# A change to a kernel

A Trainium2 kernel in raw Bass for eight cores. Each change is traced through the code before it is run; then its result is given, and at the end why.

## The inputs

From the reference program:

~~~python
kernel_name = 'mk_seq_postln_d1_jaxref_1024_1dc81e'
def setup_inputs(seed: int = 0):
    np.random.seed(seed)
    _w = jnp.asarray
    def _L0_attn_setup():
        import jax, jax.numpy as jnp
        import numpy as np
        N_HEADS = 16
        CHUNK = 128
        def _phi(x):
            return jax.nn.elu(x) + 1.0
        key = jax.random.key(seed)
        ks = jax.random.split(key, 5)
        d = 1024
        scale = (2.0 / (d + d)) ** 0.5
        W = lambda k: jax.random.normal(k, (d, d), jnp.float32) * scale
        return {'x': jax.random.normal(ks[0], (4, 4096, d), jnp.float32), 'Wq': W(ks[1]), 'bq': jnp.zeros((d,), jnp.float32), 'Wk': W(ks[2]), 'bk': jnp.zeros((d,), jnp.float32), 'Wv': W(ks[3]), 'bv': jnp.zeros((d,), jnp.float32), 'Wo': W(ks[4]), 'bo': jnp.zeros((d,), jnp.float32)}
    _L0_attn_in = _L0_attn_setup()
    def _L0_ffn_setup():
        import jax, jax.numpy as jnp
        import numpy as np
        TOP_K = 2
        key = jax.random.key(seed)
        k1, k2, k3 = jax.random.split(key, 3)
        B, S, H, E = (4, 2048, 1024, 8)
        x = jax.random.normal(k1, (B, S, H), dtype=jnp.float32)
        gate_w = jax.random.normal(k2, (E, H), dtype=jnp.float32) / np.sqrt(H)
        gate_b = jnp.zeros((E,), dtype=jnp.float32)
        expert_w = jax.random.normal(k3, (E, H, H), dtype=jnp.float32) / np.sqrt(H)
        expert_b = jnp.zeros((E, H), dtype=jnp.float32)
        return {'x': x, 'gate_w': gate_w, 'gate_b': gate_b, 'expert_w': expert_w, 'expert_b': expert_b}
    _L0_ffn_in = _L0_ffn_setup()
    _d = {
        "L0_attn_x": _L0_attn_in["x"],
        "L0_attn_Wq": _L0_attn_in["Wq"],
        "L0_attn_bq": _L0_attn_in["bq"],
        "L0_attn_Wk": _L0_attn_in["Wk"],
        "L0_attn_bk": _L0_attn_in["bk"],
        "L0_attn_Wv": _L0_attn_in["Wv"],
        "L0_attn_bv": _L0_attn_in["bv"],
        "L0_attn_Wo": _L0_attn_in["Wo"],
        "L0_attn_bo": _L0_attn_in["bo"],
        "L0_ffn_gate_w": _L0_ffn_in["gate_w"],
        "L0_ffn_gate_b": _L0_ffn_in["gate_b"],
        "L0_ffn_expert_w": _L0_ffn_in["expert_w"],
        "L0_ffn_expert_b": _L0_ffn_in["expert_b"],
    }
    _x0 = _d["L0_attn_x"]
    _d["L0_attn_x"] = jax.random.normal(jax.random.fold_in(jax.random.key(seed), 1), (8, 4096, 1024), dtype=_x0.dtype)
    del _x0
    return _d
~~~

## The kernel

This version passes the check below. Parts that the changes do not touch are left out, as marked.

~~~python
import numpy as np
from contextlib import ExitStack
import concourse.bass as bass
import concourse.mybir as mybir
from concourse.bass_utils import run_bass_kernel_spmd
F32 = mybir.dt.float32
BF16 = mybir.dt.bfloat16
I32 = mybir.dt.int32
U32 = mybir.dt.uint32
AF = mybir.ActivationFunctionType
ALU = mybir.AluOpType
AX = mybir.AxisListType
S = 4096
DM = 1024
NE = 8
KB = 8
NCH = 32
NSC = 8
CAP = 4096
NROW = NE * CAP + 128
NT = 39
NDYN = 31
FW = 1048
F_TOK, F_POS, F_GATE = 1040, 1041, 1043
BW = 1040
OOB = 1 << 20
EPS = 1e-5
W_AT = 16512
ORDER = [0, 1, 2, 4, 5, 6, 3, 7]
C_TRI, C_IOTA, C_B16, C_B32, C_P, C_T1 = 0, 128, 144, 160, 176, 177
C_BQ, C_BK, C_BV, C_GB, C_GW, C_TOK = 178, 186, 194, 202, 210, 274
C_N = 306
class Streams:
    def __init__(self, nc, es):
        self.nc = nc
        self.es = es
        self.q = {k: [] for k in ("PE", "DVE", "ACT", "POOL", "SP")}
        self.sem = {}
        self.seen = {k: {} for k in self.q}
    def _sem(self, name):
        if name not in self.sem:
            self.sem[name] = [self.es.enter_context(self.nc.semaphore(name)), 0]
        return self.sem[name]
    def wait(self, eng, *toks):
        for tok in toks:
            if tok is None or tok[1] <= 0:
                continue
            name, val = tok
            if self.seen[eng].get(name, 0) >= val:
                continue
            self.seen[eng][name] = val
            h = self._sem(name)[0]
            self.q[eng].append(lambda e, h=h, v=val: e.wait_ge(h, v))
    def op(self, eng, fn, inc=None, k=1):
        if inc is None:
            self.q[eng].append(fn)
            return None
        s = self._sem(inc)
        s[1] += k
        h = s[0]
        self.q[eng].append(lambda e, fn=fn, h=h, k=k: fn(e).then_inc(h, k))
        return (inc, s[1])
    def last(self, name):
        return (name, self._sem(name)[1])
def build():
    nc = bass.Bass("TRN2", target_bir_lowering=False)
    ext = lambda n, sh, d=F32: nc.dram_tensor(n, sh, d, kind="ExternalInput").ap()
# ... lines 68 to 70 left out
    dew = ext("ew", [NE, 128, KB, DM])
    deb = ext("eb", [NE, DM])
    dbo = ext("bo", [128, DM])
    dcb = ext("cb", [128, C_N])
    dcc = ext("cc", [128, 256])
    dout = nc.dram_tensor("out", [S, DM], F32, kind="ExternalOutput").ap()
    drm = lambda n, sh, d: nc.dram_tensor(n, sh, d, kind="Internal").ap()
# ... lines 78 to 82 left out
    sb = lambda n, sh, d: es.enter_context(nc.sbuf_tensor(n, sh, d))
    W = [sb(f"W{k}", [128, 8 * DM], BF16) for k in range(KB)]
    wcol = lambda m, k, c0, n: W[k][:, m * DM + c0: m * DM + c0 + n]
    xt = [[wcol(4, k, j * 512, 512) for k in range(KB)] for j in range(2)]
    qt = [[wcol(5, f, j * 512, 512) for f in range(KB)] for j in range(2)]
    kt = [[wcol(6, f, j * 512, 512) for f in range(KB)] for j in range(2)]
    msc = [[wcol(7, 2 * j + hf, 0, 1024) for hf in range(2)] for j in range(2)]
    attn = [wcol(7, 4 + j, 0, 1024) for j in range(2)]
    attnT = [wcol(7, 6 + j, 0, 1024) for j in range(2)]
    AR = sb("AR", [128, 18120], F32)
    ar_at = [0]
    def area(n, d=F32):
        per = 1 if d == F32 else 2
        lo = ar_at[0] * per
        ar_at[0] += n // per
        return (AR[:] if d == F32 else AR[:].bitcast(d))[:, lo:lo + n]
    vext_t = area(8320, BF16)
    vext = lambda j, c: vext_t[:, j * 4160 + c * 1040: j * 4160 + (c + 1) * 1040]
    tmp = area(2048)
    x0c = [area(1024) for j in range(2)]
    ktm = [area(1024, BF16) for j in range(2)]
    x1b = [area(BW, BF16) for j in range(3)]
    x1T = [area(1024, BF16) for j in range(2)]
    cbc = area(1024)
    S_b = [area(1040, BF16) for j in range(2)]
    xf = [area(FW) for j in range(4)][::-1]
    padt = xf[3]
    ar_end = ar_at[0]
    ar_at[0] = 0
    NXT, NXF, NY = 6, 8, 4
    xTb = [area(1024, BF16) for j in range(NXT)]
    XF = [area(FW) for j in range(NXF)]
    Y = [area(1024) for j in range(NY)]
    xb = [area(1040, BF16) for j in range(2)]
    R = [XF[6 + j // 2].bitcast(BF16)[:, j % 2 * BW:(j % 2 + 1) * BW] for j in range(4)] + xb
    assert ar_end == 18120 and ar_at[0] <= ar_end - FW
    S_f = sb("S_f", [128, 520], F32)
    cb = sb("cbs", [128, C_N], F32)
    id_b = sb("id_b", [128, 128], BF16)
    stri_b = sb("stri_b", [128, 128], BF16)
    ones_b = sb("ones_b", [128, 128], BF16)
    gw_b = sb("gw_b", [128, 64], BF16)
    eb16 = sb("eb16", [16, 1024], BF16)
    tok_i = sb("tok_i", [128, 32], I32)
    acc16 = [sb(f"acc16{j}", [128, 16], BF16) for j in range(2)]
    lnst = [sb(f"lnst{j}", [128, 12], F32) for j in range(3)]
    mnv = [sb(f"mnv{j}", [128, 2], F32) for j in range(3)]
    rstd = [sb(f"rstd{j}", [128, 1], F32) for j in range(3)]
    nmr = [sb(f"nmr{j}", [128, 1], F32) for j in range(3)]
    epst = sb("epst", [128, 1], F32)
    nht = sb("nht", [128, 1], F32)
    rden = [sb(f"rden{j}", [128, 16], F32) for j in range(2)]
    lg = [sb(f"lg{j}", [128, 8], F32) for j in range(2)]
    ngm = [sb(f"ngm{j}", [128, 1], F32) for j in range(2)]
    eg = [sb(f"eg{j}", [128, 8], F32) for j in range(2)]
    sg = [sb(f"sg{j}", [128, 1], F32) for j in range(2)]
    rg = [sb(f"rg{j}", [128, 1], F32) for j in range(2)]
    t8 = [sb(f"t8{j}", [128, 8], F32) for j in range(2)]
    ix8 = [sb(f"ix8{j}", [128, 8], U32) for j in range(2)]
    ixf = [sb(f"ixf{j}", [128, 2], F32) for j in range(2)]
    oh = [sb(f"oh{j}", [128, 16], BF16) for j in range(2)]
    pr = [sb(f"pr{j}", [128, 16], F32) for j in range(2)]
    wT = [sb(f"wT{j}", [16, 128], BF16) for j in range(2)]
    st16 = lambda i: S_f[:, i * 16:(i + 1) * 16]
    st16i = lambda i: S_f[:].bitcast(I32)[:, i * 16:(i + 1) * 16]
    nf, cum, le, len_, pp, pidx = [st16(i) for i in range(6)]
    ni, nx, up, pad_i = [st16i(i) for i in range(6, 10)]
    ecol, scol = S_f[:, 160:162], S_f[:, 162:164]
    tab = S_f[:].bitcast(I32)[:, 164:168]
    PS = es.enter_context(nc.psum_tensor("PS", [128, 4096], F32))
    PSB = PS[:].bitcast(BF16)
    bank = lambda b, n=512: PS[:, b * 512: b * 512 + n]
    bankb = lambda b: PSB[:, b * 1024:(b + 1) * 1024]
    Q = Streams(nc, es)
    bfree = {b: [] for b in range(8)}
    ring = [0]
    def take():
        b = 4 + ring[0] % 4
        ring[0] += 1
        Q.wait("PE", *bfree[b])
        return b
    def dma(eng, sem, out, in_):
        return Q.op(eng, lambda e: e.dma_start(out, in_), inc=sem, k=16)
    limits = {}
    def limit(e, n):
        if n not in limits:
            r = e.alloc_register(f"limit{n}")
            e.reg_mov(r, n)
            limits[n] = r
        return limits[n]
    def scatter(sem, out, idx, in_, last):
        return Q.op("POOL", lambda e: e.indirect_dma_start(
            out=out, out_offset=bass.IndirectOffsetOnAxis(ap=idx, axis=0),
            in_=in_, in_offset=None, bounds_check=limit(e, last), oob_is_err=False),
            inc=sem, k=16)
    def gather(sem, out, in_, idx, last):
        return Q.op("POOL", lambda e: e.indirect_dma_start(
            out=out, out_offset=None, in_=in_,
            in_offset=bass.IndirectOffsetOnAxis(ap=idx, axis=0),
            bounds_check=limit(e, last), oob_is_err=False), inc=sem, k=16)
    v_cb = dma("SP", "dcb", cb[:], dcb)
    v_bo = dma("SP", "dbo", cbc, dbo)
    dma("POOL", "dcc", id_b[:], dcc[:, 0:128])
    v_cc = dma("POOL", "dcc", stri_b[:], dcc[:, 128:256])
    first = [None] * KB
    for k in range(KB):
        dma("POOL", f"dq{k}", xt[0][k], dxt[0, :, k, :])
        first[k] = dma("POOL", f"dq{k}", wcol(0, k, 0, DM), dw[0][:, k, :])
    xt_tok = {0: None}
    def load_xt(s, free):
        Q.wait("POOL", *free)
        j = s % 2
        for k in range(KB):
            xt_tok[s] = dma("POOL", f"dxt{j}", xt[j][k], dxt[s, :, k, :])
    load_xt(1, [])
    for k in range(KB):
        wk_tok = dma("POOL", "dk", wcol(1, k, 0, DM), dw[1][:, k, :])
    for k in range(KB):
        wv_tok = dma("POOL", "dv", wcol(2, k, 0, DM), dw[2][:, k, :])
    for k in range(KB):
        wo_tok = dma("POOL", "dwo", wcol(3, k, 0, DM), dw[3][:, k, :])
    dma("POOL", "deb", eb16[0:8, :], deb)
    v_eb = dma("POOL", "deb", eb16[8:16, :], deb)
    Q.op("DVE", lambda e: e.memset(vext_t, 1.0), inc="cdv")
    Q.op("DVE", lambda e: e.memset(S_f[:], 0.0), inc="cdv")
    Q.op("DVE", lambda e: e.memset(S_b[0], 0.0), inc="cdv")
    Q.op("DVE", lambda e: e.memset(S_b[1], 0.0), inc="cdv")
    Q.op("DVE", lambda e: e.memset(ones_b[:], 1.0), inc="cdv")
    Q.op("DVE", lambda e: e.memset(epst[:], EPS), inc="cdv")
    Q.op("DVE", lambda e: e.memset(nht[:], -0.5), inc="cdv")
    def make_pad(tile):
        v0 = Q.op("DVE", lambda e: e.memset(tile, 0.0), inc="cdv")
        Q.wait("DVE", v0)
        Q.op("DVE", lambda e: e.memset(tile.bitcast(I32)[:, 512:513], OOB), inc="cdv")
        return Q.op("DVE", lambda e: e.memset(
            tile.bitcast(I32)[:, F_TOK:F_TOK + 1], OOB), inc="cdv")
    v_pad = make_pad(padt)
    for j in range(3):
        v_pad = Q.op("DVE", lambda e, j=j: e.memset(x1b[j][:, 1024:BW], 0.0), inc="cdv")
        v_pad = Q.op("DVE", lambda e, j=j: e.memset(xf[j][:, 1024:FW], 0.0), inc="cdv")
    Q.wait("DVE", v_cb)
    Q.op("DVE", lambda e: e.tensor_copy(gw_b[:], cb[:, C_GW:C_GW + 64]), inc="cdv")
    Q.op("DVE", lambda e: e.tensor_copy(tok_i[:], cb[:, C_TOK:C_TOK + 32]), inc="cdv")
    v_const = Q.op("DVE", lambda e: e.tensor_copy(
        acc16[0][:], cb[:, C_B32:C_B32 + 16]), inc="cdv")
    v_bvb = Q.op("DVE", lambda e: e.tensor_copy(
        x1b[0][:, 0:1024].rearrange("p (k m) -> p k m", m=128),
        cb[:, C_BV:C_BV + 8].unsqueeze(2).broadcast_to([128, 8, 128])), inc="cdv")
    acc_tok = [v_const, None]
    Q.wait("ACT", v_cb)
    Q.wait("PE", v_const, v_cc)
    Q.wait("ACT", v_const)
    Q.wait("POOL", v_const)
    zb0 = padt.bitcast(BF16)[:, 0:BW]
    ini_tok = [None]
    def init_rows(e_i, after):
        r = slice(e_i * CAP, e_i * CAP + 128)
        Q.wait("SP", v_pad, after)
        dma("SP", "dini", xs[r, :], zb0)
        ini_tok[0] = dma("SP", "dini", xfd[r, :], padt)
        xf_free[3] = [ini_tok[0]]
    qt_tok = [[None] * KB, [None] * KB]
# ... lines 245 to 252 left out
    def unit_mm(s, u, b, k):
# ... lines 254 to 258 left out
        else:
            c, hh = (u - 16) // 2, u % 2
            lt = xt[j][k][:, c * 128:(c + 1) * 128]
            rh = wcol(2, k, hh * 512, 512)
        return Q.op("PE", lambda e: e.matmul(bank(b), lt, rh, start=(k == 0),
                                             stop=(k == KB - 1)),
                    inc="cpe" if k == KB - 1 else None)
    def unit_out(s, u, b, vpe):
        j = s % 2
        unit_done[(s, u)] = vpe
        if u < 16:
# ... lines 270 to 276 left out
            Q.wait("ACT", vpe, et_free[i])
            Q.op("ACT", lambda e: e.activation(e1, bank(b), AF.Exp, bias=bc), inc="cac")
            va = Q.op("ACT", lambda e: e.activation(e2, bank(b), AF.Relu, bias=bc),
                      inc="cac")
            bfree[b] = [va]
            Q.wait("DVE", va, *(qt_free, kt_free)[m][j])
            vd = Q.op("DVE", lambda e: e.scalar_tensor_tensor(
                dst, e1, 1.0, e2, ALU.min, ALU.add), inc="cdv")
            et_free[i] = vd
            (qt_tok, kt_tok)[m][j][f] = vd
        else:
            c, hh = (u - 16) // 2, u % 2
            dst = vext(j, c)[:, hh * 520:(hh + 1) * 520].rearrange(
                "p (h w) -> p h w", w=65)[:, :, 0:64]
            Q.wait("ACT", vpe, *v_free[j][c])
            va = Q.op("ACT", lambda e: e.activation(
                dst, bank(b).rearrange("p (h w) -> p h w", w=64), AF.Copy), inc="cac")
            bfree[b] = [va]
            v_tok[j][c][hh] = va
    def unit(s, u):
        b = take()
        Q.wait("PE", xt_tok[s])
        vpe = None
        for k in range(KB):
            vpe = unit_mm(s, u, b, k)
        unit_out(s, u, b, vpe)
# ... lines 303 to 309 left out
    for s, us, tok in ((1, range(0, 8), xt_tok[1]), (0, range(8, 16), wk_tok),
                       (0, range(16, 18), wv_tok)):
        Q.wait("PE", tok)
        for u in us:
# ... lines 314 to 317 left out
            unit_out(s, u, i, vpe)
    Id = id_b[:]
    ktm_tok, ktm_free = [None, None], [None, None]
    msc_tok, msc_free = [[None, None], [None, None]], [None, None]
# ... lines 322 to 339 left out
    def preset_x0(g):
        Q.wait("SP", *(et_free if own(g) else [x0_free[g % 2]]), c_tok[0])
        x0_set[g] = dma("SP", f"dc{g % 2 + 2 * own(g)}", x0b(g), cbc)
    def add_x0(g):
        Q.wait("POOL", x0_set[g])
        x0_add[g] = Q.op("POOL", lambda e: e.dma_start(
            x0b(g), dx[g * 128:(g + 1) * 128, :], accum_op=ALU.add),
            inc=f"dx{g % 2 + 2 * own(g)}", k=16)
    def stage_kt(g):
        p, c, j = (g // 4) % 2, g % 4, g % 2
        b = take()
        vpe = None
        for f in range(KB):
            Q.wait("PE", kt_tok[p][f])
            vpe = Q.op("PE", lambda e, f=f: e.transpose(
                bankb(b)[:, f * 128:(f + 1) * 128],
                kt[p][f][:, c * 128:(c + 1) * 128], Id),
                inc="cpe" if f == KB - 1 else None)
        Q.wait("DVE", vpe, ktm_free[j])
        ktm_tok[j] = Q.op("DVE", lambda e: e.tensor_copy(ktm[j], bankb(b)), inc="cdv")
        bfree[b] = [ktm_tok[j]]
    def stage_scores(g):
        p, c, j = (g // 4) % 2, g % 4, g % 2
        done = [None, None]
        for hf in range(2):
            Q.wait("PE", *bfree[2 * hf], *bfree[2 * hf + 1])
            for jj in range(4):
                f = hf * 4 + jj
                Q.wait("PE", qt_tok[p][f], kt_tok[p][f])
                for par in range(2):
                    r = slice(par * 64, par * 64 + 64)
                    cc = slice(c * 128, (c + 1) * 128)
                    o = PS[:, (2 * hf + par) * 512 + jj * 128:
                           (2 * hf + par) * 512 + (jj + 1) * 128]
# ... lines 374 to 378 left out
            msc_tok[j][hf] = Q.op("DVE", lambda e, hf=hf: e.tensor_tensor(
                msc[j][hf].rearrange("p (h w) -> p h w", w=128),
                PS[:, hf * 1024:(hf + 1) * 1024].rearrange("p (h w) -> p h w", w=128),
                cb[:, C_TRI:C_TRI + 128].unsqueeze(1).broadcast_to([128, 8, 128]),
                ALU.mult), inc="cdv")
# ... lines 384 to 422 left out
        vd = Q.op("DVE", lambda e: e.tensor_tensor(
            attn[j].rearrange("p (b h w) -> p b h w", h=4, w=64),
            num[:, :, :, 0:64],
            rden[j][:].rearrange("p (b h w) -> p b h w", h=4, w=1).broadcast_to(
                [128, 4, 4, 64]), ALU.mult), inc="cdv")
# ... lines 428 to 430 left out
    def stage_state(g):
# ... lines 432 to 434 left out
        vpe = None
        for hf in range(2):
            b = take()
            for jj in range(4):
                for par in range(2):
                    h = hf * 8 + 2 * jj + par
                    vpe = Q.op("PE", lambda e, b=b, jj=jj, par=par, h=h: e.matmul(
# ... lines 442 to 444 left out
                        inc="cpe" if (jj, par) == (3, 1) else None)
            sl = slice(hf * 260, hf * 260 + 260)
            Q.wait("DVE", vpe, sf_tok[hf], *(sb_tok[g - 1] if g > 0 else []))
            sf_tok[hf] = Q.op("DVE", lambda e, b=b, sl=sl: e.tensor_tensor(
                S_f[:, sl], bank(b, 260), S_f[:, sl], ALU.add), inc="cdv")
            bfree[b] = [sf_tok[hf]]
        ktm_free[j] = vpe
        v_free[p][c] = [vpe]
        out = []
        for par in range(2):
            r = slice(par * 64, par * 64 + 64)
            Q.wait("ACT", *sf_tok, sb_free[j])
            out.append(Q.op("ACT", lambda e, r=r, par=par: e.activation(
                S_b[j][r, :].rearrange("p (f w) -> p f w", w=130)[:, :, par * 65:par * 65 + 65],
                S_f[r, :].rearrange("p (f w) -> p f w", w=65), AF.Copy), inc="cac"))
        sb_tok[g] = out
    def stage_attnT(g):
# ... lines 462 to 464 left out
        vpe = None
        for f in range(KB):
            vpe = Q.op("PE", lambda e, f=f: e.transpose(
                bankb(b)[:, f * 128:(f + 1) * 128],
                attn[j][:, f * 128:(f + 1) * 128], Id),
                inc="cpe" if f == KB - 1 else None)
        attn_free[j] = vpe
        Q.wait("ACT", vpe, attnT_free[j])
        attnT_tok[j] = Q.op("ACT", lambda e: e.activation(attnT[j], bankb(b), AF.Copy),
                            inc="cac")
        bfree[b] = [attnT_tok[j]]
    def stage_oproj(g):
        j, x, y = g % 2, g % 4, g % 3
        Q.wait("PE", attnT_tok[j], wo_tok)
        vb = None
        for hh in range(2):
            b = take()
            vpe = None
            for k in range(KB):
                vpe = Q.op("PE", lambda e, b=b, k=k, hh=hh: e.matmul(
                    bank(b), attnT[j][:, k * 128:(k + 1) * 128],
                    wcol(3, k, hh * 512, 512),
                    start=(k == 0), stop=(k == KB - 1)),
                    inc="cpe" if k == KB - 1 else None)
            sl = slice(hh * 512, (hh + 1) * 512)
            Q.wait("DVE", vpe, x0_add[g], *xf_free[x])
            vr = Q.op("DVE", lambda e, b=b, sl=sl: e.tensor_tensor(
                xf[x][:, sl], bank(b), x0b(g)[:, sl], ALU.add), inc="cdv")
            bfree[b] = [vr]
            Q.wait("DVE", vr)
            vb = Q.op("DVE", lambda e, sl=sl, hh=hh: e.bn_stats(
                lnst[y][:, hh * 6:(hh + 1) * 6], xf[x][:, sl]), inc="cdv")
            x0_free[j] = vr
        attnT_free[j] = vpe
# ... lines 499 to 501 left out
        ve = Q.op("POOL", lambda e: e.tensor_tensor(
            rstd[y][:], mnv[y][:, 1:2], epst[:], ALU.add), inc="cpl")
        Q.wait("POOL", ve)
        vp = Q.op("POOL", lambda e: e.tensor_tensor(
            rstd[y][:], rstd[y][:], nht[:], ALU.pow), inc="cpl")
        Q.wait("POOL", vp)
        res_tok[g] = Q.op("POOL", lambda e: e.tensor_scalar(
            nmr[y][:], mnv[y][:, 0:1], rstd[y][:, 0:1], -1.0, ALU.mult, op1=ALU.mult),
            inc="cpl")
    def stage_ln(g):
        x, y, z = g % 4, g % 3, g % 3
        val = xf[x][:, 0:1024]
        Q.wait("ACT", res_tok[g], *x1b_free[z])
        x1b_tok[g] = Q.op("ACT", lambda e: e.activation(
            x1b[z][:, 0:1024], val, AF.Identity, bias=nmr[y][:, 0:1],
            scale=rstd[y][:, 0:1]), inc="cac")
        Q.wait("ACT", x1b_tok[g])
        ln_tok[g] = Q.op("ACT", lambda e: e.activation(
            val, val, AF.Identity, bias=nmr[y][:, 0:1], scale=rstd[y][:, 0:1]),
            inc="cac")
    def stage_x1T(g):
        x, j = g % 3, g % 2
        b = take()
        Q.wait("PE", x1b_tok[g])
        vpe = None
        for f in range(KB):
            vpe = Q.op("PE", lambda e, f=f: e.transpose(
                bankb(b)[:, f * 128:(f + 1) * 128],
                x1b[x][:, f * 128:(f + 1) * 128], Id),
                inc="cpe" if f == KB - 1 else None)
        x1b_free[x] = [vpe]
        Q.wait("ACT", vpe, x1T_free[j])
        x1T_tok[g] = Q.op("ACT", lambda e: e.activation(x1T[j], bankb(b), AF.Copy),
                          inc="cac")
        bfree[b] = [x1T_tok[g]]
    def stage_gate(g):
# ... lines 538 to 540 left out
        vpe = None
        for k in range(KB):
            vpe = Q.op("PE", lambda e, k=k: e.matmul(
                bank(b, 8), x1T[j][:, k * 128:(k + 1) * 128],
                gw_b[:, k * 8:(k + 1) * 8], start=(k == 0), stop=(k == KB - 1)),
                inc="cpe" if k == KB - 1 else None)
        x1T_free[j] = vpe
        Q.wait("DVE", vpe, *small_free[j])
        vl = Q.op("DVE", lambda e: e.tensor_tensor(
            lg[j][:], bank(b, 8), cb[:, C_GB:C_GB + 8], ALU.add), inc="cdv")
        bfree[b] = [vl]
        Q.wait("DVE", vl)
# ... lines 553 to 555 left out
        gate_tok[g] = Q.op("ACT", lambda e: e.activation(
            eg[j][:], lg[j][:], AF.Exp, bias=ngm[j][:, 0:1], accum_out=sg[j][:]),
            inc="cac")
    def stage_top2(g):
        j, x = g % 2, g % 4
# ... lines 561 to 565 left out
        vg = Q.op("DVE", lambda e: e.tensor_scalar(
            xf[x][:, F_GATE:F_GATE + 2], t8[j][:, 0:2], rg[j][:, 0:1], None, ALU.mult),
            inc="cdv")
        Q.wait("DVE", vi)
        vf = Q.op("DVE", lambda e: e.tensor_copy(ixf[j][:], ix8[j][:, 0:2]), inc="cdv")
        Q.wait("DVE", vf, *oh_free[j])
        vo = Q.op("DVE", lambda e: e.tensor_tensor(
            oh[j][:].rearrange("p (l e) -> p l e", e=8),
            cb[:, C_IOTA:C_IOTA + 16].rearrange("p (l e) -> p l e", e=8),
            ixf[j][:].unsqueeze(2).broadcast_to([128, 2, 8]), ALU.is_equal), inc="cdv")
        oh_tok[g] = vo
        Q.wait("DVE", vo)
        fac_tok[g] = Q.op("DVE", lambda e: e.tensor_tensor(
            xf[x][:, 1024:1040].rearrange("p (l e) -> p l e", e=8),
# ... lines 580 to 582 left out
    def stage_rank(g):
        j, x = g % 2, g % 4
        b = take()
        Q.wait("PE", oh_tok[g], acc_tok[j])
        Q.op("PE", lambda e: e.matmul(bank(b, 16), stri_b[:], oh[j][:],
                                      start=True, stop=False))
        vpe = Q.op("PE", lambda e: e.matmul(bank(b, 16), ones_b[:], acc16[j][:],
                                            start=False, stop=True), inc="cpe")
        Q.wait("DVE", acc_tok[j], oh_tok[g], acc_free[1 - j])
        acc_tok[1 - j] = Q.op("DVE", lambda e: e.tensor_tensor(
            acc16[1 - j][:], acc16[j][:], oh[j][:], ALU.add), inc="cdv")
        acc_free[j] = vpe
        Q.wait("DVE", vpe, meta_tok[g])
        vp = Q.op("DVE", lambda e: e.tensor_tensor(
            pr[j][:], bank(b, 16), oh[j][:], ALU.mult), inc="cdv")
        bfree[b] = [vp]
        oh_free[j] = [vpe]
        Q.wait("DVE", vp)
        vq = Q.op("DVE", lambda e: e.tensor_reduce(
            ixf[j][:], pr[j][:].rearrange("p (l e) -> p l e", e=8), AX.X, ALU.add),
            inc="cdv")
        Q.wait("DVE", vq)
        pos_tok[g] = Q.op("DVE", lambda e: e.tensor_copy(
            xf[x].bitcast(I32)[:, F_POS:F_POS + 2], ixf[j][:]), inc="cdv")
    def stage_meta(g):
        x, z = g % 4, g % 3
        Q.wait("POOL", *xf_free[x])
        Q.op("POOL", lambda e: e.tensor_copy(
            xf[x].bitcast(I32)[:, F_TOK:F_TOK + 1], tok_i[:, g:g + 1]), inc="cpl")
        Q.wait("POOL", *x1b_free[z])
        meta_tok[g] = Q.op("POOL", lambda e: e.tensor_copy(
            x1b[z].bitcast(I32)[:, 512:513], tok_i[:, g:g + 1]), inc="cpl")
    def stage_scatter(g):
        x, z = g % 4, g % 3
        xi = xf[x].bitcast(I32)
        Q.wait("POOL", ini_tok[0], pos_tok[g], x1b_tok[g], meta_tok[g])
        v1 = scatter(f"dsb{z}", xs, xi[:, F_POS + 1:F_POS + 2], x1b[z], NE * CAP - 1)
        Q.wait("POOL", ln_tok[g], fac_tok[g])
        v2 = scatter(f"dsf{x}", xfd, xi[:, F_POS:F_POS + 1], xf[x], NE * CAP - 1)
        x1b_free[z] = x1b_free[z] + [v1]
        xf_free[x] = [v1, v2]
    acc_free = [None, None]
    cast_n = [0]
    def cast_expert(n):
        for _ in range(n):
            i = cast_n[0]
            if i >= NE * KB:
                return
            cast_n[0] += 1
            e_i, k = i // KB, i % KB
            dma("POOL", "des", escr[e_i, :, k * 1024:(k + 1) * 1024], dew[e_i, :, k, :])
    c_tok = [None]
    def make_c():
        Q.wait("PE", v_bvb, wo_tok)
        Q.wait("DVE", v_bo)
        vd = None
        for hh in range(2):
            b = take()
            for k in range(KB):
                vpe = Q.op("PE", lambda e, b=b, k=k, hh=hh: e.matmul(
                    bank(b), x1b[0][:, k * 128:(k + 1) * 128],
                    wcol(3, k, hh * 512, 512),
                    start=(k == 0), stop=(k == KB - 1)),
                    inc="cpe" if k == KB - 1 else None)
            sl = slice(hh * 512, (hh + 1) * 512)
            Q.wait("DVE", vpe)
            vd = Q.op("DVE", lambda e, b=b, sl=sl: e.tensor_tensor(
                cbc[:, sl], bank(b), cbc[:, sl], ALU.add), inc="cdv")
            bfree[b] = [vd]
        x1b_free[0] = [vpe]
        c_tok[0] = vd
    def units_of(g):
        s, c = g // 4, g % 4
        out = [(s, 18 + 2 * c), (s, 19 + 2 * c)] if c < 3 else []
        if s + 1 < NSC:
            out += ([(s + 1, 4 * c + i) for i in range(4)] if s else
                    [(s + 1, 8 + 2 * c + i) for i in range(2)])
            if c == 3:
                out += [(s + 1, 16), (s + 1, 17)]
        return out
    w_tok = {}
    def load_w(e_i, c0=0, n=DM):
        for k in range(KB):
            w_tok[e_i] = dma("SP", f"dw{e_i}", wcol(e_i, k, c0, n),
                             escr[e_i, :, k * DM + c0:k * DM + c0 + n])
    def load_experts(g):
        if g == NCH - 6:
            Q.wait("SP", Q.last("des"), unit_done[(NSC - 1, 7)])
            load_w(0)
        if g == NCH - 5:
            Q.wait("SP", unit_done[(NSC - 1, 15)], Q.last("cpe"))
            load_w(1)
        if g == NCH - 4:
            for e_i in (4, 5, 6):
                load_w(e_i, 0, 512)
        if g == NCH - 2:
            Q.wait("SP", unit_done[(NSC - 1, 23)])
            load_w(2)
            load_w(4, 512, 512)
        if g == NCH:
            Q.wait("SP", attnT_free[(NCH - 1) % 2])
            for e_i in (3, 7):
                load_w(e_i)
        if g == NCH - 1:
            Q.wait("SP", sb_free[NCH % 2])
            for e_i in (5, 6):
                load_w(e_i, 512, 512)
    for g in range(NCH + 3):
        s, c = g // 4, g % 4
        on = lambda n: 0 <= g - n < NCH
        units = iter(units_of(g) if on(0) else [])
        def nxt():
            for su in units:
                unit(*su)
                return
        late = g >= NCH - 4
        if on(1) and g >= NCH:
            stage_attnT(g - 1)
        if on(2):
            stage_ln(g - 2)
            stage_meta(g - 2)
        if on(3):
            stage_top2(g - 3)
        if on(1) and g >= NCH:
            stage_oproj(g - 1)
        if on(0):
            stage_kt(g)
            stage_scores(g)
        if g < 2:
            for e_i in range(5 * g, min(5 * g + 5, NE + 1)):
                init_rows(e_i, msc_tok[g % 2][1])
        if not late:
            nxt()
            if on(3):
                stage_rank(g - 3)
        if on(1) and g < NCH:
            stage_attnT(g - 1)
        nxt()
        if late:
            nxt()
        if on(2):
            stage_x1T(g - 2)
# ... lines 725 to 762 left out
    Q.wait("PE", acc_tok[NCH % 2])
    vt = Q.op("PE", lambda e: e.matmul(bank(b, 16), ones_b[:], acc16[NCH % 2][:],
                                       start=True, stop=True), inc="cpe")
    def dve(fn, *toks):
        Q.wait("DVE", *toks)
        return Q.op("DVE", fn, inc="cdv")
# ... lines 769 to 771 left out
    v3 = lambda t_: t_.rearrange("p (l e) -> p l e", e=8)
    v = dve(lambda e: e.tensor_tensor(nf, bank(b, 16), B16, ALU.subtract), vt)
    bfree[b] = [v]
    v_nf = v
# ... lines 776 to 807 left out
    zb = xf[0].bitcast(BF16)[:, 0:BW]
    for e_i in range(NE):
        v_padn = scatter("dpn", xs, pad_i[:, 8 + e_i:9 + e_i], zb, NE * CAP - 1)
    tk = [ix8[j][:].bitcast(I32)[:, i:i + 1] for j in range(2) for i in range(3)]
    for name in ("dsb0", "dsb1", "dsb2", "dini"):
        Q.wait("SP", Q.last(name))
    fA = [Q.last(n) for n in ("dsf0", "dsf1", "dsf2", "dsf3", "cac", "cdv", "cpl")]
    xT_free = [[] for _ in range(NXT)]
    pair_free = {i: bfree[2 * i] + bfree[2 * i + 1] for i in range(4)}
    names = [0]
    def value(e, ap, top):
        names[0] += 1
        r = e.alloc_register(f"v{names[0]}")
        e.reg_load(r, ap)
        return e.snap(r, donate=True, min_val=0, max_val=top)
    def drop(e, exprs):
        vals = e.get_value_cache()
        for x in exprs:
            e.free_register(vals.lookup(x).val)
    def at_row(e, t, col, width, size, fn, start=0):
        if t < 8:
            r = ORDER[t] * CAP
            return fn(slice(r, r + 128))
        v = value(e, tab[t - 8:t - 7, col:col + 1], NE * CAP)
        ins = fn(bass.ds(v, 128))
        x = v * width + start if start else v * width
        drop(e, [x * size, x] + ([v * width] if start else []) + [v])
        return ins
    ring_of = lambda t, lst: (t if lst else t + NT) % NXT
    xT_tok = {}
    def expert_mm(t, lst, pi):
        i = ring_of(t, lst)
        Q.wait("PE", *pair_free[pi])
        Q.wait("PE", xT_tok[(t, lst)])
        if lst == 1:
            if t < 8:
                Q.wait("PE", w_tok[ORDER[t]])
        else:
            Q.wait("PE", wT_tok[t])
        if t >= 8:
            Q.wait("PE", v_tab)
        def run(e):
            v = None
            if t >= 8:
                v = value(e, tab[t - 8:t - 7, 2 + lst:3 + lst], 7 * DM)
            mm = None
            for hh in range(0 if lst else 2):
                e.matmul(bank(2 * pi + hh), wT[t % 2][:], eb16[:, hh * 512:hh * 512 + 512],
                         start=True, stop=False)
            for c in range(16):
                k, hh = c // 2, c % 2
                w = (wcol(ORDER[t], k, hh * 512, 512) if t < 8 else
                     W[k][:, bass.ds(v + hh * 512 if hh else v, 512)])
                mm = e.matmul(bank(2 * pi + hh), xTb[i][:, k * 128:(k + 1) * 128], w,
                              start=(lst == 1 and k == 0), stop=(k == KB - 1))
                if t >= 8:
                    x = v + 512 if hh else v
                    drop(e, [x * 2 + (W_AT + k * 16384)])
            if t >= 8:
                drop(e, [(v + 512) * 2, v + 512, v * 2, v])
            return mm
        vpe = Q.op("PE", run, inc="cpe")
        xT_free[i] = [vpe]
        return vpe
    y2_tok = [None] * NY
    tk_tok, tk_free = {}, [[] for _ in tk]
    r_tok, r_free = {}, [[] for _ in R]
    dsf = [Q.last(n) for n in ("dsf0", "dsf1", "dsf2", "dsf3")]
    turned = lambda t: t < 8 or t % 2 == 0
    tb, nturn = [bfree[6], bfree[7]], [0]
    def load_second(t):
        i, n = ring_of(t, 1), t % len(R)
        if t >= 8:
            Q.wait("SP", v_tab, v_padn)
        if turned(t):
            Q.wait("SP", *r_free[n], *(dsf if n > 3 else []))
            r_tok[t] = Q.op("SP", lambda e: at_row(
                e, t, 1, BW, 2, lambda rows: e.dma_start(R[n], xs[rows, :])),
                inc=f"dr{n}", k=16)
            return
        Q.wait("SP", *xT_free[i])
        xT_tok[(t, 1)] = Q.op("SP", lambda e: at_row(
            e, t, 1, BW, 2, lambda rows: e.dma_start_transpose(
                xTb[i].rearrange("p (k m) -> p k m", m=128), xs[rows, 0:1024])),
            inc=f"dT{i}", k=16)
        Q.wait("SP", *tk_free[n])
        tk_tok[t] = Q.op("SP", lambda e: at_row(
            e, t, 1, BW // 2, 4, lambda rows: e.dma_start(
                tk[n], xs.bitcast(I32)[rows, 512:513],
                allow_slow_non_contiguous=True), 512), inc=f"dtk{n}", k=16)
    def turn_second(t):
        i, n, b = ring_of(t, 1), t % len(R), nturn[0] % 2
        nturn[0] += 1
        Q.wait("PE", r_tok[t], *tb[b])
        for k in range(KB):
            vpe = Q.op("PE", lambda e, k=k: e.transpose(
                bankb(6 + b)[:, k * 128:(k + 1) * 128], R[n][:, k * 128:(k + 1) * 128], Id),
                inc="cpe" if k == KB - 1 else None)
        r_free[n] = [vpe]
        Q.wait("DVE", vpe, *xT_free[i])
        xT_tok[(t, 1)] = Q.op("DVE", lambda e: e.tensor_copy(xTb[i], bankb(6 + b)),
                              inc="cdv")
        tb[b] = [xT_tok[(t, 1)]]
    xf_tok, xf_out = {}, [None] * NXF
    def load_first(t):
        i = t % NXF
        Q.wait("SP", *fA, xf_out[i])
        if i >= 6:
            for j in range(4):
                Q.wait("SP", *r_free[j])
        if t >= 8:
            Q.wait("SP", v_tab, v_padf)
        xf_tok[t] = Q.op("SP", lambda e: at_row(
            e, t, 0, FW, 4, lambda rows: e.dma_start(XF[i], xfd[rows, :])),
            inc=f"df{i}", k=16)
    AHEAD, AHEADF = 5, 6
    Q.wait("SP", attnT_free[(NCH - 1) % 2], pos_tok[NCH - 1])
    for t in range(AHEAD):
        load_second(t)
    for name in ("dsf0", "dsf1", "dsf2", "dsf3"):
        Q.wait("ACT", Q.last(name))
    Q.wait("ACT", Q.last("cpe"), Q.last("cpl"), Q.last("cdv"))
    turn_second(0)
    for t in range(NT):
        pi, i, n = t % 3, t % NY, t % len(R)
        if t + AHEAD < NT:
            load_second(t + AHEAD)
        if t >= 12 and t % 4 == 0 and (t - 12) // 4 < AHEADF:
            load_first((t - 12) // 4)
        if t + 1 < NT and turned(t + 1):
            turn_second(t + 1)
        vpe = expert_mm(t, 1, pi)
        Q.wait("ACT", vpe, y2_tok[i])
        va = Q.op("ACT", lambda e, pi=pi, i=i: e.activation(
            Y[i], PS[:, pi * 1024:(pi + 1) * 1024], AF.Copy), inc="cac")
        pair_free[pi] = [va]
        Q.wait("POOL", va, r_tok[t] if turned(t) else tk_tok[t])
        idx = R[n].bitcast(I32)[:, 512:513] if turned(t) else tk[n]
        y2_tok[i] = scatter(f"dy{i}", y2d, idx, Y[i], S - 1)
        (r_free if turned(t) else tk_free)[n].append(y2_tok[i])
        if t >= 10 and t % 3 == 1 and (t - 10) // 3 < NE:
            e_i = (t - 10) // 3
            v_padf = scatter("dpf", xfd, pad_i[:, e_i:e_i + 1], xf[0], NE * CAP - 1)
    g_tok, g_free = {}, [None] * NY
    Q.wait("POOL", *y2_tok)
    xb_tok, xb_free = {}, [r_free[4], r_free[5]]
    wT_tok = {}
    tb_free = tb[0] + tb[1]
    def gather_y2(t):
        i = t % NY
        Q.wait("POOL", xf_tok[t], g_free[i])
        g_tok[t] = gather(f"dg{i}", Y[i], y2d,
                          XF[t % NXF].bitcast(I32)[:, F_TOK:F_TOK + 1], S - 1)
    def cast_first(t):
        j = t % 2
        Q.wait("ACT", xf_tok[t], *xb_free[j])
        xb_tok[t] = Q.op("ACT", lambda e: e.activation(
            xb[j], XF[t % NXF][:, 0:1040], AF.Copy), inc="cac")
    def turn_first(t):
        nonlocal tb_free
        j, i = t % 2, ring_of(t, 0)
        Q.wait("PE", xb_tok[t], *tb_free)
        Q.op("PE", lambda e: e.transpose(bankb(7)[0:16, 0:128], xb[j][:, 1024:1040], Id))
        for k in range(KB):
            vpe = Q.op("PE", lambda e, k=k: e.transpose(
                bankb(6)[:, k * 128:(k + 1) * 128], xb[j][:, k * 128:(k + 1) * 128], Id),
                inc="cpe" if k == KB - 1 else None)
        xb_free[j] = [vpe]
        Q.wait("ACT", vpe, *xT_free[i])
        xT_tok[(t, 0)] = Q.op("ACT", lambda e: e.activation(
            xTb[i], bankb(6), AF.Copy), inc="cac")
        Q.wait("ACT", *xT_free[ring_of(t - 2, 0)])
        wT_tok[t] = Q.op("ACT", lambda e: e.activation(
            wT[j][:], bankb(7)[0:16, 0:128], AF.Copy), inc="cac")
        tb_free = [xT_tok[(t, 0)], wT_tok[t]]
    def put_out(t, vo):
        i = t % NXF
        Q.wait("POOL", vo)
        xf_out[i] = scatter(f"do{i}", dout, XF[i].bitcast(I32)[:, F_TOK:F_TOK + 1],
                            XF[i][:, 0:1024], S - 1)
    st_free = [None] * 3
    Q.wait("PE", v_eb)
    for t in range(3):
        gather_y2(t)
    cast_first(0)
    cast_first(1)
    turn_first(0)
    vn = None
    for t in range(NT + 1):
        if t + AHEADF < NT:
            load_first(t + AHEADF)
        if t + 1 < NT:
            turn_first(t + 1)
        if t + 2 < NT:
            cast_first(t + 2)
        if t > 0:
            x, val = (t - 1) % 3, XF[(t - 1) % NXF][:, 0:1024]
            Q.wait("ACT", vn)
            vo = Q.op("ACT", lambda e, x=x, val=val: e.activation(
                val, val, AF.Identity, bias=nmr[x][:, 0:1], scale=rstd[x][:, 0:1]),
                inc="cac")
            st_free[x] = vo
        if t == NT:
            put_out(t - 1, vo)
            break
        pi, i, j, x = t % 3, t % NXF, t % NY, t % 3
        val = XF[i][:, 0:1024]
        vpe = expert_mm(t, 0, pi)
        Q.wait("DVE", g_tok[t], xf_tok[t], xb_tok[t])
        v1 = Q.op("DVE", lambda e, i=i, j=j, val=val: e.scalar_tensor_tensor(
            val, Y[j], XF[i][:, F_GATE + 1:F_GATE + 2], val, ALU.mult, ALU.add), inc="cdv")
        g_free[j] = v1
        Q.wait("DVE", vpe, v1)
        v2 = Q.op("DVE", lambda e, i=i, pi=pi, val=val: e.scalar_tensor_tensor(
            val, PS[:, pi * 1024:(pi + 1) * 1024], XF[i][:, F_GATE:F_GATE + 1], val,
            ALU.mult, ALU.add), inc="cdv")
        pair_free[pi] = [v2]
        Q.wait("DVE", v2, st_free[x])
        for hh in range(2):
            vb = Q.op("DVE", lambda e, i=i, x=x, hh=hh: e.bn_stats(
                lnst[x][:, hh * 6:(hh + 1) * 6], XF[i][:, hh * 512:(hh + 1) * 512]),
                inc="cdv")
        Q.wait("DVE", vb)
        va = Q.op("DVE", lambda e, x=x: e.bn_aggr(mnv[x][:], lnst[x][:]), inc="cdv")
        Q.wait("POOL", va, st_free[x])
        ve = Q.op("POOL", lambda e, x=x: e.tensor_tensor(
            rstd[x][:], mnv[x][:, 1:2], epst[:], ALU.add), inc="cpl")
        Q.wait("POOL", ve)
        vr = Q.op("POOL", lambda e, x=x: e.tensor_tensor(
            rstd[x][:], rstd[x][:], nht[:], ALU.pow), inc="cpl")
        Q.wait("POOL", vr)
        vn = Q.op("POOL", lambda e, x=x: e.tensor_scalar(
            nmr[x][:], mnv[x][:, 0:1], rstd[x][:, 0:1], -1.0, ALU.mult, op1=ALU.mult),
            inc="cpl")
        if t > 0:
            put_out(t - 1, vo)
        if t + 3 < NT:
            gather_y2(t + 3)
    for i in range(NXF):
        Q.wait("POOL", Q.last(f"do{i}"))
    with nc.Block() as block:
        @block.tensor
        def _(eng):
            for f in Q.q["PE"]:
                f(eng)
        @block.vector
        def _(eng):
            for f in Q.q["DVE"]:
                f(eng)
        @block.scalar
        def _(eng):
            for f in Q.q["ACT"]:
                f(eng)
        @block.gpsimd
        def _(eng):
            for f in Q.q["POOL"]:
                f(eng)
        @block.sync
        def _(eng):
            for f in Q.q["SP"]:
                f(eng)
    es.close()
    return nc
def _prep_shared(inputs):
    f = np.float32
    a = lambda n: np.asarray(inputs[n], f)
    blk = lambda w: np.ascontiguousarray(w.T.reshape(KB, 128, DM).transpose(1, 0, 2))
    ew = a("L0_ffn_expert_w")
    cb = np.zeros((128, C_N), f)
    p = np.arange(128)
    cb[:, C_TRI:C_TRI + 128] = np.triu(np.ones((128, 128)))
    cb[:, C_IOTA:C_IOTA + 16] = np.tile(np.arange(8), 2)
    cb[:, C_B16:C_B16 + 16] = np.tile(np.arange(8) * CAP, 2)
    cb[:, C_B32:C_B32 + 16] = np.tile(np.arange(8) * (CAP // 128), 2)
    cb[:, C_P] = p
    cb[:, C_T1] = 128 * (p + 1)
    cb[:, C_BQ:C_BQ + 8] = a("L0_attn_bq").reshape(KB, 128).T
# ... lines 1085 to 1114 left out
~~~

## The check

Each version is built for the chip and then run in the instruction-level simulator with its race detector on. The run must end, and the outputs must be finite and agree with the reference within bounds. A version can fail by a data race, a semaphore race, a deadlock, NaN or inf, wrong values, a read of memory that it has not written, or a refusal by the build. The simulator fills memory that was never written with NaN and refuses most reads of bytes that still belong to an earlier tile.

## Change 1, to the kernel above

~~~diff
--- before.py
+++ after.py
@@ -122,7 +122,7 @@
     stri_b = sb("stri_b", [128, 128], BF16)
     ones_b = sb("ones_b", [128, 128], BF16)
     gw_b = sb("gw_b", [128, 64], BF16)
-    eb16 = sb("eb16", [16, 1024], BF16)
+    eb16 = sb("eb16", [48, 512], BF16)
     tok_i = sb("tok_i", [128, 32], I32)
     acc16 = [sb(f"acc16{j}", [128, 16], BF16) for j in range(2)]
     lnst = [sb(f"lnst{j}", [128, 12], F32) for j in range(3)]
@@ -142,7 +142,7 @@
     ixf = [sb(f"ixf{j}", [128, 2], F32) for j in range(2)]
     oh = [sb(f"oh{j}", [128, 16], BF16) for j in range(2)]
     pr = [sb(f"pr{j}", [128, 16], F32) for j in range(2)]
-    wT = [sb(f"wT{j}", [16, 128], BF16) for j in range(2)]
+    wT = [sb(f"wT{j}", [48, 128], BF16) for j in range(2)]
     st16 = lambda i: S_f[:, i * 16:(i + 1) * 16]
     st16i = lambda i: S_f[:].bitcast(I32)[:, i * 16:(i + 1) * 16]
     nf, cum, le, len_, pp, pidx = [st16(i) for i in range(6)]
@@ -201,8 +201,9 @@
         wv_tok = dma("POOL", "dv", wcol(2, k, 0, DM), dw[2][:, k, :])
     for k in range(KB):
         wo_tok = dma("POOL", "dwo", wcol(3, k, 0, DM), dw[3][:, k, :])
-    dma("POOL", "deb", eb16[0:8, :], deb)
-    v_eb = dma("POOL", "deb", eb16[8:16, :], deb)
+    for r in range(4):
+        v_eb = dma("POOL", "deb", eb16[r // 2 * 32 + r % 2 * 8:r // 2 * 32 + r % 2 * 8 + 8, :],
+                   deb[:, r // 2 * 512:(r // 2 + 1) * 512])
     Q.op("DVE", lambda e: e.memset(vext_t, 1.0), inc="cdv")
     Q.op("DVE", lambda e: e.memset(S_f[:], 0.0), inc="cdv")
     Q.op("DVE", lambda e: e.memset(S_b[0], 0.0), inc="cdv")
@@ -681,8 +682,7 @@
             load_w(4, 512, 512)
         if g == NCH:
             Q.wait("SP", attnT_free[(NCH - 1) % 2])
-            for e_i in (3, 7):
-                load_w(e_i)
+            load_w(3)
         if g == NCH - 1:
             Q.wait("SP", sb_free[NCH % 2])
             for e_i in (5, 6):
@@ -852,7 +852,8 @@
                 v = value(e, tab[t - 8:t - 7, 2 + lst:3 + lst], 7 * DM)
             mm = None
             for hh in range(0 if lst else 2):
-                e.matmul(bank(2 * pi + hh), wT[t % 2][:], eb16[:, hh * 512:hh * 512 + 512],
+                rows = slice(hh * 32, hh * 32 + 16)
+                e.matmul(bank(2 * pi + hh), wT[t % 2][rows, :], eb16[rows, :],
                          start=True, stop=False)
             for c in range(16):
                 k, hh = c // 2, c % 2
@@ -924,6 +925,7 @@
     Q.wait("SP", attnT_free[(NCH - 1) % 2], pos_tok[NCH - 1])
     for t in range(AHEAD):
         load_second(t)
+    load_w(7)
     for name in ("dsf0", "dsf1", "dsf2", "dsf3"):
         Q.wait("ACT", Q.last(name))
     Q.wait("ACT", Q.last("cpe"), Q.last("cpl"), Q.last("cdv"))
@@ -967,7 +969,9 @@
         nonlocal tb_free
         j, i = t % 2, ring_of(t, 0)
         Q.wait("PE", xb_tok[t], *tb_free)
-        Q.op("PE", lambda e: e.transpose(bankb(7)[0:16, 0:128], xb[j][:, 1024:1040], Id))
+        for r in (0, 32):
+            Q.op("PE", lambda e, r=r: e.transpose(
+                bankb(7)[r:r + 16, 0:128], xb[j][:, 1024:1040], Id))
         for k in range(KB):
             vpe = Q.op("PE", lambda e, k=k: e.transpose(
                 bankb(6)[:, k * 128:(k + 1) * 128], xb[j][:, k * 128:(k + 1) * 128], Id),
@@ -976,9 +980,9 @@
         Q.wait("ACT", vpe, *xT_free[i])
         xT_tok[(t, 0)] = Q.op("ACT", lambda e: e.activation(
             xTb[i], bankb(6), AF.Copy), inc="cac")
-        Q.wait("ACT", *xT_free[ring_of(t - 2, 0)])
-        wT_tok[t] = Q.op("ACT", lambda e: e.activation(
-            wT[j][:], bankb(7)[0:16, 0:128], AF.Copy), inc="cac")
+        Q.wait("DVE", vpe, *xT_free[ring_of(t - 2, 0)])
+        wT_tok[t] = Q.op("DVE", lambda e: e.tensor_copy(
+            wT[j][:], bankb(7)[0:48, 0:128]), inc="cdv")
         tb_free = [xT_tok[(t, 0)], wT_tok[t]]
     def put_out(t, vo):
         i = t % NXF
@@ -992,24 +996,26 @@
     cast_first(0)
     cast_first(1)
     turn_first(0)
-    vn = None
-    for t in range(NT + 1):
+    vn = {}
+    for t in range(NT + 2):
         if t + AHEADF < NT:
             load_first(t + AHEADF)
+        if t + 3 < NT:
+            gather_y2(t + 3)
         if t + 1 < NT:
             turn_first(t + 1)
         if t + 2 < NT:
             cast_first(t + 2)
-        if t > 0:
-            x, val = (t - 1) % 3, XF[(t - 1) % NXF][:, 0:1024]
-            Q.wait("ACT", vn)
+        if t > 1:
+            x, val = (t - 2) % 3, XF[(t - 2) % NXF][:, 0:1024]
+            Q.wait("ACT", vn[t - 2])
             vo = Q.op("ACT", lambda e, x=x, val=val: e.activation(
                 val, val, AF.Identity, bias=nmr[x][:, 0:1], scale=rstd[x][:, 0:1]),
                 inc="cac")
             st_free[x] = vo
-        if t == NT:
-            put_out(t - 1, vo)
-            break
+            put_out(t - 2, vo)
+        if t >= NT:
+            continue
         pi, i, j, x = t % 3, t % NXF, t % NY, t % 3
         val = XF[i][:, 0:1024]
         vpe = expert_mm(t, 0, pi)
@@ -1036,13 +1042,9 @@
         vr = Q.op("POOL", lambda e, x=x: e.tensor_tensor(
             rstd[x][:], rstd[x][:], nht[:], ALU.pow), inc="cpl")
         Q.wait("POOL", vr)
-        vn = Q.op("POOL", lambda e, x=x: e.tensor_scalar(
+        vn[t] = Q.op("POOL", lambda e, x=x: e.tensor_scalar(
             nmr[x][:], mnv[x][:, 0:1], rstd[x][:, 0:1], -1.0, ALU.mult, op1=ALU.mult),
             inc="cpl")
-        if t > 0:
-            put_out(t - 1, vo)
-        if t + 3 < NT:
-            gather_y2(t + 3)
     for i in range(NXF):
         Q.wait("POOL", Q.last(f"do{i}"))
     with nc.Block() as block:
~~~

### Trace

1. The hunks, in order.
- `eb16` becomes `[48, 512]` and `wT[j]` becomes `[48, 128]`, both bf16.
- The `deb` loads become four, into rows 0, 8, 32 and 40, with columns halved.
- `load_w(7)` moves from `load_experts(NCH)` to after the first five `load_second` calls (SP, `dw7`, W column block 7).
- The bias matmul takes rows `hh*32 .. hh*32+16`.
- `turn_first` transposes the factor columns twice, to bank 7 rows 0 and 32. The `wT` copy goes to DVE over `[0:48]`.
- The last loop runs to `NT + 2`. Normalisation and `put_out` lag by two tiles, `vn` is a dict, and `gather_y2(t + 3)` moves to the top.

2. Bias table. For r = 0..3 the destinations start at 0, 8, 32 and 40. The sources are columns 0:512 for r = 0, 1 and 512:1024 for r = 2, 3, each `[8, 512]`. `v_eb` is `deb` = 64, the sum of all four, and `Q.wait("PE", v_eb)` precedes the second phase. Rows 16..31 of `eb16` are never written, but the matmul reads only 0:16 and 32:48. The fp32 to bf16 cast stays on POOL, where the Trainium skill (DMA: Bandwidth & Descriptors) places casts. `eb16` takes 1024 bytes instead of 2048 per partition, so space shrinks.

3. Bias matmul. For hh = 1, operands `wT[t % 2][32:48, :]` and `eb16[32:48, :]` both start at partition 32, a legal row tile, and the output is bank `2*pi + 1`. For hh = 0 the row tile is 0 and the bank is `2*pi`. The two row tiles write different banks. The K=128 matmuls that follow accumulate into the same banks with `start=False`, and they use the whole array. Each bank has one `start=True` in its group, so the sums are bias plus product.

4. Do the double transposes write legal places? Output `bankb(7)[32:48, 0:128]` starts at 32, a column tile, with 128 even bf16 elements per row. The copy reads 48 partitions, and rows 16..31 are written by neither transpose. Are those bytes unwritten? `turn_second` put full 128-partition transposes into `bankb(6 + b)` with b = `nturn[0] % 2`, so bank 7 columns 0:1024 hold finite bf16 data on every partition. The copied rows 16..31 of `wT` are then never used. This closes.

5. Ordering of the `wT` copy. DVE waits `vpe`, the last transpose increment, and matmul-class instructions complete in order on PE, so both factor transposes are finished. For WAR on `wT[j]`, `*xT_free[ring_of(t - 2, 0)]` at `turn_first(t)` holds `expert_mm(t - 2)`. For t = 2, called in trip 1, that is the mm of trip 0. `expert_mm` waits `wT_tok[t]`, now `cdv`. `tb_free` holds both copies, and PE waits for them before the next transposes. ACT reads bank 6 while DVE reads bank 7, so no bank is shared.

6. `load_w(7)`. It now comes later on SP than the retained `attnT_free` wait and `load_w(3)`, so every ordering it had before remains. `w_tok[7]` is set before the loop that reaches `ORDER[7]` = 7 at t = 7. The five `load_second` calls ahead of it wait on `dsf`, `r_free` and scatters, and none of them waits on `dw7`. No cycle appears.

7. Statistics buffers. Trip t uses x = t % 3. Earlier in the same trip ACT handles tile t-2, and tile t-3 was handled in trip t-1, so `st_free[t % 3]` is the activation of tile t-3. At t = 3, `st_free[0]` is tile 0's activation from trip 2. DVE and POOL both wait on it. Trips 39 and 40 handle tiles 37 and 38 with `vn[37]` and `vn[38]`, both set. This closes.

8. Gather at the top. Trip t fills Y[(t+3) % 4] = Y[(t-1) % 4] and waits `g_free`, set to `v1` of tile t-1 in trip t-1. At t = 0, Y[3] is covered by `Q.wait("POOL", *y2_tok)`. At t = 35 the gather for tile 38 is the last. This closes.

9. Is the XF ring still protected by the two-tile lag? `load_first(t + 6)` heads trip t and takes slot (t+6) % 8 = (t-2) % 8. Its guard is `Q.wait("SP", *fA, xf_out[i])`, and the token is read while the code is being traced. `xf_out[(t-2) % 8]` is assigned by `put_out(t-2, vo)`. Formerly that call stood at the end of trip t-1, before this load. Now it stands in trip t, after this load.
- t = 0: tile 6, slot 6, a first use in this ring, guarded by `r_free`.
- t = 1: tile 7, slot 7, likewise.
- t = 2: tile 8, slot 0. `xf_out[0]` is still None, since `put_out(0)` is recorded lower in this same trip.
- t = 10: tile 16, slot 0. `xf_out[0]` is tile 0's scatter, while the slot holds tile 8.
- t = 32: tile 38, slot 6. The token is tile 22's, while the slot holds tile 30.

10. Does another SP wait order tile 8's load after tile 0? `fA` was fixed at the end of the first part. `v_tab` and `v_padf` are earlier tokens too. The `r_free[j]` waits made for slots 6 and 7 name first-phase transposes and `dy` scatters. None follows tile 0's second-phase work: `cast_first(0)`, the two `scalar_tensor_tensor` updates of `XF[0]`, `bn_stats`, the in-place activation, and the `do0` scatter that reads `XF[0]`. SP can therefore issue `e.dma_start(XF[0], xfd[rows, :])` while DVE, ACT and POOL still use those bytes. SP is its own queue, so the program position orders nothing.

11. Side effects of the same missing wait. `df0` takes a second +16 with nothing making SP know that the waits for 16 have passed. Tile 0's token and values could also be replaced by tile 8's, giving wrong rows. This follows from the same unordered overwrite.

12. Weighing. The bias split, the DVE copy, `load_w(7)`, the statistics ring and the Y ring all close. The XF ring does not: from trip 2 on, every refill lacks a wait for the tile leaving its slot, on every schedule. The race detector should meet an unordered DMA write to `XF[0]` against tile 0's accesses. Wrong values rank second. The forecast is a data race.

Verdict before the run: it fails with a data race (chance of passing: 3 in 100).

### Result

The version failed with a data race.

~~~text
RaceCondition: Single-core race (core 0)
WRITE(AR) without proper synchronization with prior op READ(AR) which is Activation instruction #582, but this WRITE is only synchronized with Activation instructions through #581. The current op is SDMA packets on HWDGE queue of SP (qSPDynamicHW) engines 0,1,2,3,4,5,6,7,8,9,10,11,12,13,14,15 (#202 on engine 0).
Prior Instruction I-13823 : ACT Activation out=[dt.bfloat16@AR_set+31104:[[36240, 128], [1, 1040]]] in=[dt.float32@AR_set+3072:[[18120, 128], [1, 1040]], 0, 1, 0] func=ActivationFunctionType.Copy  update:S[cac]++1
Current Instruction I-15905 :  SP DMACopy out=[dt.float32@AR_set+3072:[[18120, 128], [1, 1048]], R64[SP_bcreg0_lo:SP_bcreg0_hi]] in=[dt.float32@xfd_set:R[SP_tmp_15903][[1048, 128], [1, 1048]], R64[SP_bcreg0_lo:SP_bcreg0_hi]] queue=qSPDynamicHW mode=Copy oob_is_err=True cce_op=AluOpType.bypass single_packet=False ant_dge_precooked=True  update:S[df0]+=16
~~~

## Trying a fix

Steps 9 and 10 found this. The write at `AR_set+3072` on `df0` is tile 8's load into `XF[0]`; Activation #582 is `cast_first(0)`. The load needs slot (t-2) % 8's `do` token, so it must be traced after `put_out(t - 2, vo)`, keeping the two-tile lag.

~~~diff
--- before.py
+++ after.py
@@ -999,6 +999,4 @@
     vn = {}
     for t in range(NT + 2):
-        if t + AHEADF < NT:
-            load_first(t + AHEADF)
         if t + 3 < NT:
             gather_y2(t + 3)
@@ -1015,4 +1013,6 @@
             st_free[x] = vo
             put_out(t - 2, vo)
+        if t + AHEADF < NT:
+            load_first(t + AHEADF)
         if t >= NT:
             continue
~~~

At trip 2 `xf_out[0]` holds tile 0's scatter, which follows its cast, updates and activation, so tile 8's load and the second `df0` increment are ordered. Trips 0 and 1 keep their `r_free` guards. Tile t+6 is first read in trip t+3, so no wait cycle appears. The remaining risk is hidden: the split bias matmul, or the copy of rows 16..31 from bank 7, may be refused. Chance of passing: 84 in 100.

The patched version passed the check.

The pass confirms that the refill now follows its slot's release in the simulator; the patched version was not run on a chip. The patch cures the fault. Moving the load below `put_out` gives up only a refill that started before its slot was free, and keeps the two-tile lag and the other parts of change 1. The forecast's worry over the bias split and the bank 7 copy did not materialise.

## Why change 1 failed

A token read while the queues are built names only a release recorded above that read. The rule comes from the code: `Q.wait("SP", *fA, xf_out[i])` takes whatever `xf_out[i]` holds then. Before the change, `put_out(t - 1, vo)` stood near the end of each trip from trip 1 on, so the next trip's load found the departing tile's scatter. A chip could be harmed too (not run): engines meet only through semaphores, as the Trainium skill's architecture page states, and the DMA can overwrite live rows.

The trace in hindsight. The forecast was right. Step 9 decided it, by running trips 2, 10 and 32 and asking which tile's scatter `xf_out[i]` named; step 10 then looked for another SP wait and found none. The recount of step 9 holds.

The message names only the race on `AR`. In the patched version the second load on `df0` waits for `do0`, which follows the waits on the first load.

To carry over. When a change moves a release or a refill in a loop and the token is picked up while the queues are built, rerun the first and a later reuse of each ring slot and check that the release of the departing tile is recorded above the refill, unless another wait orders the two.
